# Two attention layers, a ternary feed-forward block and top-2 mixture of experts

A Trainium2 kernel in raw Bass, and a series of changes to it. Each change is traced through the code, then its result is given.

Every engine walks the same list of steps, `ORDER` (VectorE a reordered copy, `DVE_ORDER`), and does its part of each step. TensorE results pass through two PSUM rings of two slots each: `big`, with three banks per slot in banks 0 to 5, and `small`, with one bank per slot in banks 6 and 7. TensorE adds one to `written[ring]` on the last matmul of a step, ScalarE or VectorE waits for that count in `filled`, and the reader's `give_back` raises a `freed` count that `acquire` awaits before the slot is used again. In the expert phase the dispatched rows are loaded into `dtok`, transposed into `dT`, multiplied in `up` into `hE` and in `down` into `eo`, with buffers alternating by `e % 2`. The `combine` steps add the two gated expert rows of each token to its residual.

## The inputs

The reference program's inputs, by name, type and shape:

~~~text
x: float32 [4, 256, 256]
fside_BxSxS_0: float32 [4, 256, 256]
cond_512: float32 [4, 64]
L0_cond_w: float32 [256]
L0_cond_u: float32 [256]
L0_attn_Wq: float32 [256, 256]
L0_attn_bq: float32 [256]
L0_attn_Wk: float32 [256, 256]
L0_attn_bk: float32 [256]
L0_attn_Wv: float32 [256, 256]
L0_attn_bv: float32 [256]
L0_attn_Wo: float32 [256, 256]
L0_attn_bo: float32 [256]
L0_cond2_w: float32 [256]
L0_cond2_u: float32 [256]
L0_ffn_W1: float32 [1024, 256]
L0_ffn_b1: float32 [1024]
L0_ffn_W2: float32 [256, 1024]
L0_ffn_b2: float32 [256]
L1_cond_w: float32 [256]
L1_cond_u: float32 [256]
L1_attn_Wq: float32 [256, 256]
L1_attn_Wk: float32 [256, 256]
L1_attn_Wv: float32 [256, 256]
L1_attn_Wb: float32 [256, 16]
L1_attn_bb: float32 [16]
L1_attn_Wo: float32 [256, 256]
L1_cond2_w: float32 [256]
L1_cond2_u: float32 [256]
L1_ffn_wg: float32 [256, 8]
L1_ffn_fc1_w: float32 [8, 256, 1024]
L1_ffn_fc1_b: float32 [8, 1024]
L1_ffn_fc2_w: float32 [8, 1024, 256]
L1_ffn_fc2_b: float32 [8, 256]
~~~

## The kernel

This version passes the check below. Parts that the changes do not touch are left out, as marked.

~~~python
from contextlib import ExitStack
import numpy as np
import concourse.bass as bass
from concourse import mybir
F32 = mybir.dt.float32
BF16 = mybir.dt.bfloat16
I32 = mybir.dt.int32
ALU = mybir.AluOpType
ACT = mybir.ActivationFunctionType
AX = mybir.AxisListType
P = 128
B, T, D = 4, 256, 256
N = B * T
CT = D // P
H = 16
HD = D // H
HALF = HD // 2
QT = T // P
VW = HD + 1
NW = 3
NV = 3
GH = 4
NG = H // GH
HID = 1024
MT = HID // P
E = 8
CAP = 2 * N // E
TD = 64
NT = N // P
BLK = 32
NB = P // BLK
RUNS_Q = ((0, 1), (0, 2), (1, 3), (0, 1))
RUNS_K = ((0, 2), (0, 2), (0, 1), (2, 3))
SROWS = sum(hi - lo for lo, hi in RUNS_Q) * HD
MROWS = SROWS + 2
MASKED = -1e30
NO_KEY = 1e20
TWO_BF16_ONES = float(np.array([0x3F803F80], np.uint32).view(np.float32)[0])
EXP30 = float(np.exp(np.float32(30.0)))
ROUND = 12582912.0
QMAX = 7.0
THRESHOLD = 0.05
SCORE_SCALE = 1.0 / HD ** 0.5
RINGS = {
    "proj": ("big", ("act", "dve")), "scores": ("big", ("dve",)), "probs": ("big", ("act",)),
    "kscores": ("big", ("act",)), "kprobs": ("big", ("act",)),
    "pv": ("big", ("act",)), "otr": ("big", ("dve",)),
    "oT": ("big", ("act",)), "wo": ("big", ("dve",)),
    "fc1": ("big", ("act",)), "fc2": ("big", ("act",)),
    "ytok": ("big", ("act",)), "xtok": ("big", ("dve",)), "dispT": ("big", ("dve",)),
    "up": ("big", ("act",)), "down": ("big", ("dve",)),
    "max": ("small", ("act",)), "kmax": ("small", ("act",)),
    "beta": ("big", ("dve",)),
    "gather": ("small", ("dve",)), "solve": ("small", ("dve",)),
    "route": ("small", ("dve",)), "rank": ("small", ("dve",)),
}
def interleave(first, second):
    o = []
    for i in range(max(len(first), len(second))):
        o += first[i:i + 1] + second[i:i + 1]
    return o
def make_order():
    def groups(kind, layer, b):
        return [(kind, layer, b, j) for j in range(NG)]
    o = [("wkv", 0, 0), ("wkv", 0, 1), ("weigh", 0, 0), ("gate", 0, 0), ("proj", 0, 0), ("split", 0, 0), ("weigh", 0, 1),
         ("gate", 0, 1), ("wkv", 0, 2), ("proj", 0, 1), ("split", 0, 1), ("wkv", 1, 0), ("weigh", 0, 2)]
    o += groups("scores", 0, 0) + [("minus", 0, 0), ("max", 0, 0), ("weigh", 1, 0)]
    units = [[("wkv", 0, 3), ("wkv", 1, 1), ("weigh", 0, 3), ("weigh", 1, 1), ("wkv", 2, 0), ("largest", 0), ("largest", 1),
              ("weigh", 2, 0)],
# ... lines 70 to 72 left out
    for b in range(B):
        o += [("probs", 0, b, 0), ("probs", 0, b, 1)]
        if b + 1 < B:
            o.append(("scores", 0, b + 1, 0))
        o += [("probs", 0, b, 2), ("probs", 0, b, 3)]
        if b + 1 < B:
# ... lines 79 to 83 left out
    o += [("wkv", 3, 0), ("wkv", 3, 1)]
    o += [("fc1", h, m) for h in range(2) for m in range(MT)]
    o += [("weigh", 3, 0), ("wkv", 3, 2), ("weigh", 3, 1), ("fc2", 0, 0), ("wkv", 3, 3), ("weigh", 3, 2), ("fc2", 0, 1),
          ("weigh", 3, 3), ("fc2", 1, 0), ("fc2", 1, 1), ("quant",)]
# ... lines 88 to 94 left out
    for b in range(B):
# ... lines 96 to 99 left out
        if b + 1 < B:
            ahead += [[g] for g in groups("scores", 1, b + 1)]
            ahead[-1].append(("minus", 1, b + 1))
        if b + 2 < B:
            ahead += [[g] for g in groups("kscores", 1, b + 2)]
            ahead[-3].append(("max", 1, b + 1))
            ahead.append([])
            ahead.append([("kmax", 1, b + 2)])
        elif b + 1 < B:
            ahead.append([])
            ahead.append([("max", 1, b + 1)])
        if b and b + 1 < B:
            ahead[0][0:0] = [("den", b + 1), ("blocks", b + 1)]
        o += sum(interleave(solve, ahead), [])
        o += [("pv", 1, b)]
        if b + 2 < B:
            o += groups("kprobs", 1, b + 2)
        behind = [[("otr", 1, b)]]
        if b + 1 < B:
            behind += [[g] for g in groups("probs", 1, b + 1)]
        behind += [[("oT", 1, b)], [("wo", 1, b), ("gate", 3, b)]]
        if b + 3 < B:
            behind[5:5] = [[("gate", 2, b + 3)], [("proj", 1, b + 3)], [("split", 1, b + 3), ("beta", b + 3)]]
    o += sum(behind, [])
    o += [("route",)] + [("ytok", i) for i in range(B)] + [("rank",)] + [("xtok", i) for i in range(B)]
    o += [("dispT", 0), ("up", 0, 0), ("dispT", 1), ("up", 0, 1)]
    for e in range(E):
        if e + 1 < E:
            o.append(("up", e + 1, 0))
            if e + 2 < E:
                o.append(("dispT", e + 2))
        o.append(("down", e))
        if e + 1 < E:
            o.append(("up", e + 1, 1))
    o += [("combine", t) for t in range(NT)]
    return o
ORDER = make_order()
def lag(order):
    o, held, solving = [], [], False
    for step in order:
        chain = step[0] in ("inverse", "gather", "solve")
        if step[0] == "inverse":
            solving = True
        if solving and not chain:
            held.append(step)
            continue
        o.append(step)
        if step[0] == "solve" and step[2] == QT * NB - 1 or not solving:
            solving = solving and step[-1] == 0
        if chain and step[-1] == 1 or not solving:
            o += held
            held = []
    return o + held
DVE_ORDER = lag(ORDER)
def count_rings():
    seen = {"big": 0, "small": 0}
    freed = {(r, s, e): 0 for r in seen for s in range(2) for e in ("act", "dve")}
    out = {}
# ... lines 158 to 169 left out
USE = count_rings()
NUMBER = {}
for _step in ORDER:
    NUMBER[_step] = sum(1 for s in NUMBER if s[0] == _step[0])
CONSTS = {"ident": P, "tri": P, "ones": P, "cos": T, "sin": CT * T, "masks": 4 * P, "rev": E,
          "trash": 2 * NT}
CONST_W = sum(CONSTS.values())
CONST_AT = {}
_at = 0
for _k, _w in CONSTS.items():
    CONST_AT[_k] = _at
    _at += _w
COLS = {"w": 4 * CT, "u": 4 * CT, "bq": CT, "bk": CT, "bo": CT, "b1": MT, "b2": CT, "fb1": E * MT}
COL_W = sum(COLS.values())
COL_AT = {}
_at = 0
for _k, _w in COLS.items():
    COL_AT[_k] = _at
    _at += _w
def program(nc, d):
    with ExitStack() as ctx:
        def sem(name):
            return ctx.enter_context(nc.semaphore(name))
        words = (nc.sbuf_usable_end - nc.sbuf_base) // 4 - 16
        arena = ctx.enter_context(nc.sbuf_tensor("arena", [P, words], F32))
        psum = ctx.enter_context(nc.psum_tensor("psum", [P, 8, 512], F32))
        top = [0]
        def take(n, at=None):
            if at is None:
                at, top[0] = top[0], top[0] + n
                assert top[0] <= words, (top[0], words)
            return arena[:, at:at + n]
        def v3(ap, a):
            return ap.rearrange("p (a b) -> p a b", a=a)
        const = take(CONST_W)
        c_ = {k: const[:, CONST_AT[k]:CONST_AT[k] + w] for k, w in CONSTS.items()}
        ident, tri, ones = c_["ident"], c_["tri"], c_["ones"]
        cols = take(COL_W)
# ... lines 208 to 210 left out
        QK, KQ, QK_STRICT, KQ_STRICT = range(4)
# ... lines 212 to 214 left out
        bbb = take(H)
        small = take(80)
        xT = v3(take(CT * N), CT)
        G = [v3(take(CT * N), CT) for _ in range(2)]
# ... lines 219 to 261 left out
        def oraw(layer, b):
            return v3(oraw0 if layer == 0 else invT[b % 2], 4)
# ... lines 264 to 283 left out
        def tern_tmp(i):
            return v3(tern_flat, (CT, MT)[i])
        def x_count(g, b):
            return (g - 1) * B + b + 1
        def stack_count(name, layer, b):
            n = b // 2 + 1
            if layer and name != "kq":
                n += B // 2
            return 16 * len(RUNS_Q) * n
        def row_count(name, layer, b):
            n = b // 2 + 1
            if layer and name == "q":
                n += B // 2
            return 16 * n
        R = {}
        rt_at = [0]
        def ra(n):
            rt_at[0] += n
            return rt[:, rt_at[0] - n:rt_at[0]]
# ... lines 303 to 312 left out
        def big(slot, bank):
            return psum[:, 3 * slot + bank, :]
        def wide(slot):
            return psum[:, 3 * slot:3 * slot + 2, :]
        def single(slot):
            return psum[:, 6 + slot, :]
        loaded = {k: sem(f"loaded_{k}") for k in
# ... lines 320 to 369 left out
        HALVES = [slice(i * H // 2, (i + 1) * H // 2) for i in range(2)]
        def bt(b):
            return slice(b * T, (b + 1) * T)
        def wait_done(eng, step, by):
            ring, slot, n, before = USE[step]
            eng.wait_ge(freed[ring, slot, by], before[by] + 1)
        def n_before(step, kind=None):
            return NUMBER[step]
        @block.sync
        def _(sp):
            sp.dma_start(cond, d["cond"].rearrange("(o b) t -> o b t", o=1).to_broadcast([P, B, TD])).then_inc(loaded["cond"], 16)
            sp.dma_start(cols, d["columns"]).then_inc(loaded["const"], 16)
            sp.dma_start(fsT, d["fsT"]).then_inc(loaded["fs"], 16)
            sp.dma_start(const, d["consts"]).then_inc(loaded["const"], 16)
            sp.dma_start(xT, d["xT"]).then_inc(loaded["x"], 16)
            for w_, n_ in ((wq, "wq0"), (wk, "wk0"), (wv, "wv0"), (wo, "wo0")):
                sp.dma_start(w_, d[n_]).then_inc(loaded["att0"], 16)
            sp.dma_start(bvb, d["bv"].rearrange("(o c) -> o c", o=1).to_broadcast([P, D])).then_inc(loaded["att0"], 16)
            sp.dma_start(bbb, d["bb"].rearrange("(o c) -> o c", o=1).to_broadcast([P, H])).then_inc(loaded["att0"], 16)
            sp.dma_start(wb, d["wb"]).then_inc(loaded["att0"], 16)
            sp.dma_start(w1, d["w1T"]).then_inc(loaded["tern"], 16)
            sp.dma_start(w2, d["w2T"]).then_inc(loaded["tern"], 16)
            sp.wait_ge(zeroed, 1)
            sp.dma_start(d["disp"][0:E * CAP, :].rearrange("(p a) c -> p a c", p=P),
                         zero.unsqueeze(1).to_broadcast([P, E * CAP // P, D])).then_inc(disp_zero, 16)
            def load_expert(e):
                for i, last in enumerate((("up", e - NW, 1), ("down", e - NW))):
                    if e >= NW:
                        sp.wait_ge(written["big"], USE[last][2] + 1)
                    sp.dma_start(fcw[e % NW][i], d[("fc1", "fc2")[i]][e]).then_inc(w_loaded[e % NW], 16)
            def load_dispatched(e):
                if e >= 2:
                    sp.wait_ge(written["big"], USE["dispT", e - 2][2] + 1)
                sp.dma_start(dtok[e % 2], d["disp"][e * CAP:(e + 1) * CAP, :].rearrange("(s p) c -> p s c", p=P)
                             ).then_inc(dtok_loaded[e % 2], 16)
            for step in ORDER:
                kind = step[0]
                if kind == "split":
                    _, layer, b = step
                    par = b % 2
                    n = NUMBER[step]
                    sp.wait_ge(parts_ready, n + 1)
                    for i in range(2):
                        sp.dma_start(d["parts"][n, i].rearrange("a c p t -> p a c t"),
                                     part[:, 1 - i].rearrange("p a (c t) -> p a c t", c=CT)).then_inc(parts_used, 16)
                    sp.wait_ge(parts_used, 32 * (n + 1))
                    if b >= 2:
                        sp.wait_ge(written["big"], USE["probs", layer, b - 2, NG - 1][2] + 1)
                    elif layer == 1:
                        sp.wait_ge(written["big"], USE["probs", 0, b + 2, NG - 1][2] + 1)
                    names = [("k", 0, RUNS_K)] + ([("kq", 0, RUNS_Q)] if layer else []) + [("q", 1, RUNS_Q)]
                    for name, i, runs in names:
# ... lines 422 to 461 left out
        def _(pe):
            def acquire(step):
                ring, slot, n, before = USE[step]
                for e in ("act", "dve"):
                    if before[e]:
                        pe.wait_ge(freed[ring, slot, e], before[e])
                return slot
            def mm(out, lhsT, rhs, start=True, stop=True):
                return nc.tensor.matmul(out, lhsT, rhs, start=start, stop=stop)
            def wrote(step, ins):
                ins.then_inc(written[USE[step][0]], 1)
            count = {}
            for step in ORDER:
# ... lines 475 to 639 left out
                elif kind == "solve":
# ... lines 641 to 648 left out
                    for h in range(half * H // 2, (half + 1) * H // 2):
                        n = t * H + h
                        last = mm(single(slot)[rows, h * HD:(h + 1) * HD], invT[b % 2][rows, n * BLK:(n + 1) * BLK],
                                  zz[rows, h * HD:(h + 1) * HD])
                    wrote(step, last)
                elif kind == "route":
# ... lines 655 to 658 left out
                    for t in range(NT):
                        for ci in range(CT):
                            last = mm(single(slot)[:, t * E:(t + 1) * E], G[1][:, ci, t * P:(t + 1) * P], wg[:, ci, :],
                                      ci == 0, ci == CT - 1)
                    wrote(step, last)
                elif kind in ("ytok", "xtok"):
                    n = step[1]
                    slot = acquire(step)
                    src = G[1] if kind == "ytok" else xT
                    out = big(slot, 0).rearrange("p (t c) -> p t c", t=2)
                    for t in range(2):
                        for ct in range(CT):
                            tok = (2 * n + t) * P
                            last = nc.tensor.transpose(out[:, t, ct * P:(ct + 1) * P], src[:, ct, tok:tok + P], ident)
                    wrote(step, last)
                elif kind == "rank":
                    pe.wait_ge(choice_ready, 1)
                    slot = acquire(step)
                    for s in range(2):
                        out = single(slot)[:, s * NT * E:(s + 1) * NT * E]
                        mm(out, tri, R["oh"][s], True, False)
                        last = mm(out, ones, R["pre"][s], False, True)
                    wrote(step, last)
                elif kind == "dispT":
                    e = step[1]
                    pe.wait_ge(dtok_loaded[e % 2], 16 * (e // 2 + 1))
                    slot = acquire(step)
                    out = v3(big(slot, 0), CT)
                    for ct in range(CT):
                        for s in range(2):
                            last = nc.tensor.transpose(out[:, ct, s * P:(s + 1) * P], dtok[e % 2][:, s, ct * P:(ct + 1) * P],
                                                       ident)
                    wrote(step, last)
                elif kind == "up":
                    _, e, half = step
                    if half == 0:
                        wait_done(pe, ("dispT", e), "dve")
                        pe.wait_ge(w_loaded[e % NW], 32 * (e // NW + 1))
                    slot = acquire(step)
                    out = wide(slot).rearrange("p a (m t) -> p (a m) t", m=2)
                    for mm_ in range(MT // 2):
                        m = half * (MT // 2) + mm_
                        for ci in range(CT):
                            last = mm(out[:, mm_, :], fcw[e % NW][0][:, ci, m * P:(m + 1) * P], dT[e % 2][:, ci, :],
                                      ci == 0, ci == CT - 1)
                    wrote(step, last)
                elif kind == "down":
                    e = step[1]
                    wait_done(pe, ("up", e, 1), "act")
                    slot = acquire(step)
                    out = v3(big(slot, 0), 2)
                    for s in range(2):
                        for m in range(MT):
                            last = mm(out[:, s, :], hE[e % 2][:, m, s * P:(s + 1) * P], fcw[e % NW][1][:, m, :],
                                      m == 0, m == MT - 1)
                    wrote(step, last)
        @block.scalar
        def _(act):
            own = [0]
            def step_(ins):
                own[0] += 1
                ins.then_inc(act_own, 1)
            def settle():
                act.wait_ge(act_own, own[0])
            def filled(step):
                ring, slot, n, before = USE[step]
                act.wait_ge(written[ring], n + 1)
                return slot
            def give_back(step, ins):
                ring, slot, n, before = USE[step]
                ins.then_inc(freed[ring, slot, "act"], 1)
            A = nc.scalar.activation
            act.wait_ge(exps_ready, 1)
            A(tf[:, B:2 * B], tf[:, 0:B], ACT.Exp, scale=-1.0).then_inc(ek_ready, 1)
            act.wait_ge(loaded["const"], 32)
            A(small[:, 0:4 * CT], col["w"], ACT.Exp).then_inc(ek_ready, 1)
            act.wait_ge(exps_ready, 2)
            A(ek, ekv, ACT.Exp).then_inc(ek_ready, 1)
            act.wait_ge(exps_ready, 3)
            A(dec, dec, ACT.Exp).then_inc(ek_ready, 1)
            for step in ORDER:
# ... lines 740 to 760 left out
                elif kind == "proj":
# ... lines 762 to 778 left out
                    else:
                        if b >= NV:
                            act.wait_ge(z_ready, 2 * QT * NB * (b - NV + 1))
                        else:
                            act.wait_ge(written["big"], USE["pv", 0, B - 1][2] + 1)
                        give_back(step, A(vaug[b % NV][:, :, :, 0:HD],
                                          big(slot, 2).rearrange("p (t h e) -> p t h e", t=QT, h=H), ACT.Copy))
# ... lines 786 to 794 left out
                elif kind in ("probs", "kprobs"):
# ... lines 796 to 798 left out
                    if kind == "probs":
                        dst = prob
                        if b or layer:
                            pl, pb = (layer, b - 1) if b else (0, B - 1)
                            act.wait_ge(written["big"], USE["pv", pl, pb][2] + 1)
                    else:
                        dst = kprob[b % 2]
                        if b >= 2:
                            act.wait_ge(written["small"], USE["gather", b - 2, QT * NB - 1, 1][2] + 1)
                        elif b == 0 and j == 0:
                            act.wait_ge(gate_ready, NUMBER["weigh", 3, B - 1] + 1)
                            act.wait_ge(written["big"], USE["fc2", 1, CT - 1][2] + 1)
                    hs = slice(j * GH, (j + 1) * GH)
                    scale = 1.0 if layer else SCORE_SCALE
# ... lines 813 to 830 left out
                elif kind == "pv":
# ... lines 832 to 834 left out
                    if layer == 0:
                        if b:
                            act.wait_ge(written["big"], USE["otr", 0, b - 1][2] + 1)
                        else:
                            act.wait_ge(disp_zero, 16)
                    else:
                        act.wait_ge(written["small"], USE["solve", b, QT * NB - 1, 1][2] + 1)
                        act.wait_ge(invT_ready, b + 1)
                    give_back(step, A(oraw(layer, b), wide(slot).rearrange("p a (g t) -> p (a g) t", g=2), ACT.Copy))
                elif kind == "oT":
                    slot = filled(step)
                    n = NUMBER[step]
                    if n:
                        prev = [s for s in ORDER if s[0] == "wo"][n - 1]
                        act.wait_ge(written["big"], USE[prev][2] + 1)
                    give_back(step, A(oT, v3(big(slot, 0), CT), ACT.Copy))
                elif kind == "ternary":
                    i = step[1]
                    w_ = (w1, w2)[i]
                    act.wait_ge(tern_cnt, i + 1)
                    A(tern_tmp(i), w_, ACT.Square, accum_out=small[:, 43 + 2 * i:44 + 2 * i]).then_inc(tern_abs, 1)
                elif kind == "fc1":
                    _, h, m = step
                    slot = filled(step)
                    if NUMBER[step] == 0:
                        act.wait_ge(tern_ready, 2)
                        act.wait_ge(written["big"], USE["probs", 0, B - 1, NG - 1][2] + 1)
                    give_back(step, A(hid[:, m, h * 512:(h + 1) * 512], big(slot, 0), ACT.Gelu,
                                      bias=col["b1"][:, m:m + 1], scale=small[:, 56:57]))
                elif kind == "fc2":
                    _, h, c = step
                    slot = filled(step)
                    give_back(step, A(ffn[:, c, h * 512:(h + 1) * 512], big(slot, 0), ACT.Identity,
                                      bias=col["b2"][:, c:c + 1], scale=small[:, 57:58]))
                elif kind == "route":
                    act.wait_ge(logits_exp_in, 1)
                    A(R["exp"], R["logit"], ACT.Exp).then_inc(logits_exp, 1)
                elif kind == "ytok":
                    n = step[1]
                    slot = filled(step)
                    give_back(step, A(ytok[:, 2 * n:2 * n + 2, :], v3(big(slot, 0), 2), ACT.Copy))
                elif kind == "up":
                    _, e, half = step
                    slot = filled(step)
                    out = wide(slot).rearrange("p a (m t) -> p (a m) t", m=2)
                    if e >= 2:
                        act.wait_ge(written["big"], USE["down", e - 2][2] + 1)
                    for mm_ in range(MT // 2):
                        m = half * (MT // 2) + mm_
                        ins = A(hE[e % 2][:, m, :], out[:, mm_, :], ACT.Gelu,
                                bias=col["fb1"][:, e * MT + m:e * MT + m + 1])
                        if mm_ < MT // 2 - 1:
                            step_(ins)
                        else:
                            give_back(step, ins)
        @block.vector
        def _(dve):
            V = nc.vector
            own = [0]
            def st(ins):
                own[0] += 1
                ins.then_inc(dve_own, 1)
            def settle():
                dve.wait_ge(dve_own, own[0])
            def link(ins):
                st(ins)
                settle()
            def filled(step):
                ring, slot, n, before = USE[step]
                dve.wait_ge(written[ring], n + 1)
                return slot
            def give_back(step, ins):
                ring, slot, n, before = USE[step]
                ins.then_inc(freed[ring, slot, "dve"], 1)
            def after_give_back(step):
                ring, slot, n, before = USE[step]
                dve.wait_ge(freed[ring, slot, "dve"], before["dve"] + 1)
# ... lines 912 to 933 left out
            for step in DVE_ORDER:
# ... lines 935 to 950 left out
                elif kind == "weigh":
# ... lines 952 to 954 left out
                    if c == 2:
                        dve.wait_ge(written["big"], USE["proj", 0, b][2] + 1)
                    elif c == 3:
                        dve.wait_ge(written["big"], USE["fc1", 1, MT - 1][2] + 1)
                    dve.wait_ge(summed, n + 1)
                    link(V.tensor_scalar_max(scan[2], scan[2], 1e-8))
# ... lines 961 to 972 left out
                elif kind == "proj":
# ... lines 974 to 976 left out
                    if layer == 0:
                        if b >= NV:
                            dve.wait_ge(written["big"], USE["pv", 0, b - NV][2] + 1)
                        give_back(step, V.tensor_tensor(
                            vaug[b % NV][:, :, :, 0:HD], big(slot, 2).rearrange("p (t h e) -> p t h e", t=QT, h=H),
# ... lines 982 to 1008 left out
                elif kind == "kscores":
# ... lines 1010 to 1013 left out
                    for t in (1, 0):
# ... lines 1015 to 1020 left out
                        if j == 0 and b and t:
                            dve.wait_ge(written["small"], USE["kmax", 1, b - 1][2] + 1)
                            wait_done(dve, ("kscores", layer, b - 1, NG - 1), "act")
                        link(V.tensor_scalar_min(hi, mn, NO_KEY))
# ... lines 1025 to 1041 left out
                elif kind == "minus":
# ... lines 1043 to 1048 left out
                    if n:
                        dve.wait_ge(written["small"], USE[[s for s in ORDER if s[0] == "max"][n - 1]][2] + 1)
                    hi, lo = (mpart[:, i * QT * H:(i + 1) * QT * H].rearrange("p (h t) -> p t h", t=QT)
                              for i in range(2))
                    link(V.tensor_copy(hi, v3(mneg, QT)))
                    V.tensor_tensor(lo, v3(mneg, QT), hi, ALU.subtract).then_inc(mparts_ready["max"], 1)
                elif kind == "otr":
# ... lines 1056 to 1059 left out
                    if n:
                        prev = [s for s in ORDER if s[0] == "oT"][n - 1]
                        dve.wait_ge(written["big"], USE[prev][2] + 1)
                    r_ = v3(rec, QT)
                    link(V.reciprocal(r_, o_[:, :, :, HD]))
# ... lines 1065 to 1121 left out
                elif kind == "quant":
                    settle()
                    V.tensor_reduce(small[:, 64:65], small[:, 60:64], axis=AX.X, op=ALU.max).then_inc(amax_in, 1)
                    dve.wait_ge(amax_out, 1)
                    link(V.tensor_scalar(small[:, 66:67], small[:, 65:66], 1.0 / QMAX, 1e-8, ALU.mult, ALU.add))
# ... lines 1127 to 1148 left out
                elif kind == "blocks":
# ... lines 1150 to 1152 left out
                    if b >= 2:
                        dve.wait_ge(written["big"], USE["otr", 1, b - 2][2] + 1)
                    blk_src = invT[b % 2]
                    ring, sl, nn, before = USE["kprobs", 1, b, NG - 1]
# ... lines 1157 to 1190 left out
                elif kind == "solve":
# ... lines 1192 to 1195 left out
                    if s == 0 and b:
                        dve.wait_ge(written["big"], USE["pv", 1, b - 1][2] + 1)
                    give_back(step, V.tensor_copy(uaug[rows, t, hs, 0:HD],
                                                  v3(single(slot)[rows, 0:H * HD], H)[:, hs]))
# ... lines 1200 to 1202 left out
                    def e8(ap):
                        return ap.unsqueeze(2).to_broadcast([P, NT, E])
                    def r3(k):
                        return v3(R[k], NT)
# ... lines 1207 to 1240 left out
                elif kind == "rank":
                    slot = filled(step)
                    for s in range(2):
                        lo = single(slot)[:, s * NT * E:(s + 1) * NT * E]
                        ins = V.tensor_tensor(R["t1"] if s == 0 else R["exp"], lo, R["oh"][s], ALU.mult)
                        if s == 0:
                            st(ins)
                        else:
                            give_back(step, ins)
                    after_give_back(step)
                    settle()
                    for s in range(2):
                        pos, key, tmp = R["pos"][s], R["key"][s], R["tmp"][s]
                        tr = c_["trash"][:, s * NT:(s + 1) * NT]
                        st(V.tensor_scalar(R["base"][s], key, -float(CAP), float(E * CAP - 1), ALU.mult, ALU.add))
                        link(V.reduce_sum(pos, v3(R["t1"] if s == 0 else R["exp"], NT), AX.X))
                        st(V.tensor_scalar(R["valid"][s], pos, float(CAP), None, ALU.is_le))
                        link(V.tensor_tensor(R["slot"][s], R["base"][s], pos, ALU.add))
                        link(V.tensor_tensor(tmp, R["slot"][s], tr, ALU.subtract))
                        link(V.tensor_tensor(tmp, tmp, R["valid"][s], ALU.mult))
                        link(V.tensor_tensor(tmp, tmp, tr, ALU.add))
                        V.tensor_copy(idx_s[s], tmp).then_inc(rt_ready, 1)
                    for s in range(2):
                        link(V.tensor_tensor(R["slot"][s], R["slot"][s], R["valid"][s], ALU.mult))
                        st(V.tensor_tensor(R["gate"][s], R["gate"][s], R["valid"][s], ALU.mult))
                        V.tensor_copy(idx_g[s], R["slot"][s]).then_inc(gather_ready, 1)
                    settle()
                elif kind == "xtok":
                    n = step[1]
                    slot = filled(step)
                    give_back(step, V.tensor_copy(xtok[:, 2 * n:2 * n + 2, :], v3(big(slot, 0), 2)))
                    after_give_back(step)
                elif kind == "dispT":
                    e = step[1]
                    slot = filled(step)
                    if e >= 2:
                        dve.wait_ge(written["big"], USE["up", e - 2, 1][2] + 1)
                    give_back(step, V.tensor_copy(dT[e % 2], v3(big(slot, 0), CT)))
                elif kind == "down":
                    e = step[1]
                    slot = filled(step)
                    if e == 0:
                        dve.wait_ge(b2_loaded, 16)
                    if e >= 2:
                        dve.wait_ge(eo_stored[e % 2], 16 * (e // 2))
                    give_back(step, V.tensor_tensor(eo[e % 2], v3(big(slot, 0), 2),
                                                    b2b[:, e, :].unsqueeze(1).to_broadcast([P, 2, D]), ALU.add))
                elif kind == "combine":
                    t = step[1]
                    dve.wait_ge(gathered[t], 16 * 2)
                    link(V.scalar_tensor_tensor(out=outt[:, t, :], in0=got[0][:, t, :], scalar=R["gate"][0][:, t:t + 1],
                                                in1=xtok[:, t, :], op0=ALU.mult, op1=ALU.add))
                    V.scalar_tensor_tensor(out=outt[:, t, :], in0=got[1][:, t, :], scalar=R["gate"][1][:, t:t + 1],
                                           in1=outt[:, t, :], op0=ALU.mult, op1=ALU.add).then_inc(out_ready, 1)
        @block.gpsimd
        def _(pool):
            own = [0]
            def link(ins):
                own[0] += 1
                ins.then_inc(pool_own, 1)
                pool.wait_ge(pool_own, own[0])
            RED = bass.bass_isa.ReduceOp
            G_ = nc.gpsimd
            def ones_rows(layer):
                for par in range(2):
                    two = stack["k", par][SROWS:MROWS, :, :].rearrange("p h t -> p (h t)").bitcast(F32)
                    G_.memset(two, TWO_BF16_ONES).then_inc(ones_ready, 1)
                    pool.wait_ge(ones_ready, 2 * layer + par + 1)
# ... lines 1309 to 1311 left out
            for step in ORDER:
# ... lines 1313 to 1338 left out
                elif kind == "quant":
                    pool.wait_ge(amax_in, 1)
                    G_.partition_all_reduce(small[:, 65:66], small[:, 64:65], P, RED.max).then_inc(amax_out, 1)
                    pool.wait_ge(amax_out, 1)
                elif kind == "requant" and step[1] == 0:
                    wait_done(pool, ("fc2", 1, CT - 1), "act")
                    ones_rows(1)
                elif kind == "wo" and step[1] == 0 and step[2] == B - 1:
                    pool.wait_ge(written["big"], USE[step][2] + 1)
                    for w_, n_ in ((wq, "wq1"), (wk, "wk1"), (wv, "wv1"), (wo, "wo1")):
                        G_.dma_start(w_, d[n_]).then_inc(loaded["att1"], 16)
                elif kind == "route":
                    pool.wait_ge(written["big"], USE["beta", B - 1][2] + 1)
                    G_.dma_start(wb[:, :, 0:E], d["wg"]).then_inc(loaded["att1"], 16)
                elif kind == "blocks":
# ... lines 1354 to 1374 left out
                elif kind == "dispT" and step[1] == 0:
                    wait_done(pool, ("ytok", B - 1), "act")
                    pool.wait_ge(disp_zero, 16)
                    for s in range(2):
# ... lines 1379 to 1393 left out
def _tables():
# ... lines 1395 to 1406 left out
    out["rev"] = np.tile(E - np.arange(E), (P, 1))
    out["trash"] = E * CAP + np.arange(2 * NT)[None, :] * P + p[:, None]
    return np.concatenate([np.asarray(out[k], np.float32) for k in CONSTS], axis=1)
def _rows(a):
    return np.ascontiguousarray(a.reshape(-1, P, a.shape[-1]).transpose(1, 0, 2))
def _col(a):
    return a.reshape(-1, P).T
def kernel(**inputs):
# ... lines 1415 to 1435 left out
    for name, arr in arrays.items():
        arrays[name] = np.ascontiguousarray(arr)
        d[name] = nc.dram_tensor(name, arr.shape, mybir.dt.from_np(arr.dtype), kind="ExternalInput").ap()
    d["parts"] = nc.dram_tensor("parts", (2 * B, 2, 3, CT, P, T), BF16, kind="Internal").ap()
    d["disp"] = nc.dram_tensor("dispatched", (E * CAP + 2 * N, D), F32, kind="Internal").ap()
    d["eo"] = nc.dram_tensor("expert_rows", (E * CAP, D), F32, kind="Internal").ap()
    d["out"] = nc.dram_tensor("out", (N, D), F32, kind="ExternalOutput").ap()
# ... lines 1443 to 1446 left out
~~~

## The check

Each version is built for the chip and then run in the instruction-level simulator with its race detector on. The run must end, and the outputs must be finite and agree with the reference within bounds. A version can fail by a data race (a PSUM bank conflict among them), a semaphore race, a deadlock, NaN or inf, wrong values, a read of memory that it has not written, or a refusal by the build. The simulator fills memory that was never written with NaN and refuses most reads of bytes that still belong to an earlier tile.

## Change 1, to the kernel above

~~~diff
--- before.py
+++ after.py
@@ -47,8 +47,8 @@
     "pv": ("big", ("act",)), "otr": ("big", ("dve",)),
     "oT": ("big", ("act",)), "wo": ("big", ("dve",)),
     "fc1": ("big", ("act",)), "fc2": ("big", ("act",)),
-    "ytok": ("big", ("act",)), "xtok": ("big", ("dve",)), "dispT": ("big", ("dve",)),
-    "up": ("big", ("act",)), "down": ("big", ("dve",)),
+    "ytok": ("big", ("act",)), "xtok": ("big", ("dve",)), "dispT": ("small", ("dve",)),
+    "up": ("big", ("act",)), "down": ("small", ("dve",)),
     "max": ("small", ("act",)), "kmax": ("small", ("act",)),
     "beta": ("big", ("dve",)),
     "gather": ("small", ("dve",)), "solve": ("small", ("dve",)),
@@ -395,11 +395,11 @@
             def load_expert(e):
                 for i, last in enumerate((("up", e - NW, 1), ("down", e - NW))):
                     if e >= NW:
-                        sp.wait_ge(written["big"], USE[last][2] + 1)
+                        sp.wait_ge(written[USE[last][0]], USE[last][2] + 1)
                     sp.dma_start(fcw[e % NW][i], d[("fc1", "fc2")[i]][e]).then_inc(w_loaded[e % NW], 16)
             def load_dispatched(e):
                 if e >= 2:
-                    sp.wait_ge(written["big"], USE["dispT", e - 2][2] + 1)
+                    sp.wait_ge(written["small"], USE["dispT", e - 2][2] + 1)
                 sp.dma_start(dtok[e % 2], d["disp"][e * CAP:(e + 1) * CAP, :].rearrange("(s p) c -> p s c", p=P)
                              ).then_inc(dtok_loaded[e % 2], 16)
             for step in ORDER:
@@ -683,7 +683,7 @@
                     e = step[1]
                     pe.wait_ge(dtok_loaded[e % 2], 16 * (e // 2 + 1))
                     slot = acquire(step)
-                    out = v3(big(slot, 0), CT)
+                    out = v3(single(slot), CT)
                     for ct in range(CT):
                         for s in range(2):
                             last = nc.tensor.transpose(out[:, ct, s * P:(s + 1) * P], dtok[e % 2][:, s, ct * P:(ct + 1) * P],
@@ -706,7 +706,7 @@
                     e = step[1]
                     wait_done(pe, ("up", e, 1), "act")
                     slot = acquire(step)
-                    out = v3(big(slot, 0), 2)
+                    out = v3(single(slot), 2)
                     for s in range(2):
                         for m in range(MT):
                             last = mm(out[:, s, :], hE[e % 2][:, m, s * P:(s + 1) * P], fcw[e % NW][1][:, m, :],
@@ -1275,7 +1275,7 @@
                     slot = filled(step)
                     if e >= 2:
                         dve.wait_ge(written["big"], USE["up", e - 2, 1][2] + 1)
-                    give_back(step, V.tensor_copy(dT[e % 2], v3(big(slot, 0), CT)))
+                    give_back(step, V.tensor_copy(dT[e % 2], v3(single(slot), CT)))
                 elif kind == "down":
                     e = step[1]
                     slot = filled(step)
@@ -1283,7 +1283,7 @@
                         dve.wait_ge(b2_loaded, 16)
                     if e >= 2:
                         dve.wait_ge(eo_stored[e % 2], 16 * (e // 2))
-                    give_back(step, V.tensor_tensor(eo[e % 2], v3(big(slot, 0), 2),
+                    give_back(step, V.tensor_tensor(eo[e % 2], v3(single(slot), 2),
                                                     b2b[:, e, :].unsqueeze(1).to_broadcast([P, 2, D]), ALU.add))
                 elif kind == "combine":
                     t = step[1]
~~~

The change moves the `dispT` and `down` results from the `big` PSUM ring to the `small` one, with their matmul outputs, VectorE reads and the load waits on the sync queue. Two things are to be checked: whether ScalarE's wait in `up` ensures that `("down", e - 2)` has finished reading `hE[e % 2]`, and whether each `single(slot)` bank is free when `dispT` or `down` writes it.

`ORDER` runs `("down", e - 2)`, then `("up", e - 1, 1)`, then `("up", e, 0)`. Before ScalarE writes `hE[e % 2]`, `filled(step)` waits for the last matmul of that `up` step. The Trainium skill's page "TensorE: Matmul & The Clock Gate" states that MATMULs start and complete in program order, so the earlier `down` reads are over.

The following `act.wait_ge(written["big"], USE["down", e - 2][2] + 1)` compares a `small` index with the `big` semaphore. At most 142 `small` steps precede `("dispT", 0)`: 8 `max`, 4 `kmax`, up to 64 `gather`, up to 64 `solve`, `route`, `rank`. `("down", 5)` follows 8 `dispT` and 5 `down` more, so at most 156 is awaited. The 168 `big` steps before any `up` already exceed that; the wait never blocks, and `filled` supplies the order.

`single(slot)` is bank 6 or 7, and `big` covers 0 to 5. `acquire` awaits `freed["small", slot, ...]`; the only readers, VectorE's copy and add, carry `give_back`, matching `("dve",)`. Each output is 2 x 256 fp32, one 2048-byte bank, so the slot covers every byte.

Verdict: it passes the check.

Result: the version passed the check.

## Change 2, on top of change 1

~~~diff
--- before.py
+++ after.py
@@ -878,7 +878,7 @@
                     slot = filled(step)
                     out = wide(slot).rearrange("p a (m t) -> p (a m) t", m=2)
                     if e >= 2:
-                        act.wait_ge(written["big"], USE["down", e - 2][2] + 1)
+                        act.wait_ge(written["small"], USE["down", e - 2][2] + 1)
                     for mm_ in range(MT // 2):
                         m = half * (MT // 2) + mm_
                         ins = A(hE[e % 2][:, m, :], out[:, mm_, :], ACT.Gelu,
~~~

The change makes ScalarE, in `up`, wait for `("down", e - 2)` on `written["small"]` instead of `written["big"]`. Two things are to be checked: whether the awaited count on `written["small"]` means that the `down` matmuls have finished reading `hE[e % 2]`, and whether TensorE can reach that count without first needing the PSUM slot that the waiting `up` step has yet to give back.

`("down", e - 2)` issues 2 x 8 = 16 matmuls that read `hE[e % 2]`, and `wrote(step, last)` adds one to `written[USE[step][0]]`, now `written["small"]`, on the sixteenth. Only TensorE raises this semaphore, once per `small` step, so the value `USE["down", e - 2][2] + 1` appears with that matmul. The Trainium skill's page "PSUM — Partial Sum Buffer" says that an update attached to an engine instruction fires on its completion and that matmuls complete in program order. All sixteen have then read `hE[e % 2]`.

ScalarE reaches this wait only after `filled(step)`, that is, after the last matmul of `("up", e, half)` is done. For e = 2, `ORDER` has `("down", 0)`, `("up", 1, 1)`, `("up", 2, 0)`, `("dispT", 3)`, `("down", 1)`, `("up", 2, 1)`: TensorE has passed `("down", 0)` before either half. The count is already there, and the wait returns.

`down` itself needs a `small` slot, bank 6 or 7, freed by VectorE, and `wait_done(pe, ("up", e, 1), "act")` for its own expert, an earlier ScalarE step. Neither needs the slot that the waiting `up` holds, so no circle forms.

Verdict: it passes the check.

Result: the version passed the check.

## Change 3, on top of change 2

~~~diff
--- before.py
+++ after.py
@@ -683,7 +683,7 @@
                     e = step[1]
                     pe.wait_ge(dtok_loaded[e % 2], 16 * (e // 2 + 1))
                     slot = acquire(step)
-                    out = v3(single(slot), CT)
+                    out = v3(big(slot, 0), CT)
                     for ct in range(CT):
                         for s in range(2):
                             last = nc.tensor.transpose(out[:, ct, s * P:(s + 1) * P], dtok[e % 2][:, s, ct * P:(ct + 1) * P],
~~~

The change makes TensorE write the `dispT` transposes to `big(slot, 0)`, while the step stays in the `small` ring and VectorE still copies from `single(slot)`. Two things are to be checked: whether no `up` step holds the `big(slot, 0)` bank when the transposes write it, and whether the copy into `dT[e % 2]` reads the bank that received the transposes.

The `big` ring takes 168 steps before `("dispT", 0)`, so `("xtok", 2)` is index 166, in slot 0, and VectorE copies it from `big(0, 0)`, bank 0. The `small` steps before `("dispT", 0)` are 8 `max`, 4 `kmax`, `gather` and `solve` in pairs of halves, `route` and `rank`: an even number, so `dispT` 0 also gets slot 0 and its transposes write bank 0. No `up` step has run yet; the holder is `xtok` 2.

Its copy increments only `freed["big", 0, "dve"]`. TensorE waits for `dtok_loaded[0]` and, in `acquire`, for the `freed["small", 0, ...]` counts, whose last increments come from steps up to `rank`, before every `xtok`. Its latest `big` wait, for `xtok` 3, covers slot 1 and thus `xtok` 1. Nothing orders the transposes after the copy of `xtok` 2. The Trainium skill's page "PSUM — Partial Sum Buffer" calls such a same-bank write and read a collision.

The copy into `dT[0]` also reads `single(slot)`, bank 6, which never received the transposes. That fault comes second, because the copy waits for the transposes to finish.

Verdict: it fails with a data race.

Result: the version failed with a data race.

~~~text
PsumBankConflict: PSUM bank conflict (core 0): PE WRITE(psum) and the earlier DVE READ(psum) both use PSUM bank 0, partitions 0-31, and nothing orders them: the earlier instruction is DVE instruction #862 and engine PE is only synchronized with DVE instructions through #861. Two engines may not access one 2048-byte PSUM bank within the same 32-partition quadrant at the same time, reads included and whether or not their bytes overlap (here partitions 0-127 on DVE and 0-127 on PE): the bank is one single-ported RAM per partition and the hardware does not arbitrate. On trn2 the NEFF runs to completion and NRT reports TRAINIUM_NC_ERROR_TYPE_PSUM_COLLISION (NRT_EXEC_COMPLETED_WITH_ERR, code 1004), a colliding read can return corrupted data and a colliding Activation or DVE write is mostly dropped; measured for every pairing of a PE write, an Activation read or write and a DVE read or write in one block, clean across quadrants and across banks. Order the two with a semaphore wait, or put them on different banks. (neuron-cc's scheduler fences such pairs, in a pass concourse does not run; Tile serializes the accesses to each PSUM bank.)
[cut]
~~~
